# A change to a kernel

A Trainium2 kernel in raw Bass for eight cores. Each change is traced through the code before it is run; then its result is given, and at the end why.

## The inputs

The reference program's inputs, by name, type and shape, before any split over the cores:

~~~text
x: float32 [8, 112, 512]
ctx_2048: float32 [8, 375, 512]
mask_Bx1xSxS2_ff0: float32 [8, 1, 112, 375]
L0_xattn_ln1_scale: float32 [512]
L0_xattn_ln1_offset: float32 [512]
L0_xattn_wq1: float32 [512, 2048]
L0_xattn_bq1: float32 [2048]
L0_xattn_wk1: float32 [512, 2048]
L0_xattn_bk1: float32 [2048]
L0_xattn_wv1: float32 [512, 2048]
L0_xattn_bv1: float32 [2048]
L0_xattn_wo1: float32 [2048, 512]
L0_xattn_bo1: float32 [512]
L0_xattn_bias_k1: float32 [1, 1, 16, 128]
L0_xattn_bias_v1: float32 [1, 1, 16, 128]
L0_xattn_ln2_scale: float32 [512]
L0_xattn_ln2_offset: float32 [512]
L0_xattn_wq2: float32 [512, 2048]
L0_xattn_bq2: float32 [2048]
L0_xattn_wk2: float32 [512, 2048]
L0_xattn_bk2: float32 [2048]
L0_xattn_wv2: float32 [512, 2048]
L0_xattn_bv2: float32 [2048]
L0_xattn_wo2: float32 [2048, 512]
L0_xattn_bo2: float32 [512]
L0_xattn_bias_k2: float32 [1, 1, 16, 128]
L0_xattn_bias_v2: float32 [1, 1, 16, 128]
L0_xattn_ln_mlp_scale: float32 [512]
L0_xattn_ln_mlp_offset: float32 [512]
L0_xattn_w_fc1: float32 [512, 2048]
L0_xattn_b_fc1: float32 [2048]
L0_xattn_w_fc2: float32 [2048, 512]
L0_xattn_b_fc2: float32 [512]
L1_xattn_Wq: float32 [512, 512]
L1_xattn_bq: float32 [512]
L1_xattn_Wk: float32 [512, 128]
L1_xattn_bk: float32 [128]
L1_xattn_Wv: float32 [512, 128]
L1_xattn_bv: float32 [128]
L1_xattn_Wo: float32 [512, 512]
L1_xattn_bo: float32 [512]
L1_xattn_gamma: float32 [512]
L1_xattn_beta: float32 [512]
~~~

## The kernel

This version passes the check below. Parts that the changes do not touch are left out, as marked.

~~~python
from contextlib import ExitStack
import numpy as np
import concourse.bass as bass
from concourse import mybir
from concourse.alu_op_type import AluOpType as ALU
F32 = mybir.dt.float32
F32R = mybir.dt.float32r
ACT = mybir.ActivationFunctionType
AX = mybir.AxisListType
CORES = 8
P = 128
S, D = 112, 512
T = 375
T1 = T + 1
C = D // P
LAYERS = 2
H, HD = 16, 128
HG = 4
G = H // HG
GROUPS = LAYERS * G
TILES = [(0, 128), (128, 128), (256, T1 - 256)]
NT = len(TILES)
F = 2048
MG = F // D
KV, HS = 8, 16
J = 4
PAIRS = KV // 2
ORDER = [2 * p + a for a in range(2) for p in range(PAIRS)]
PICK = HS + PAIRS * P
# ... lines 30 to 34 left out
PASSES = ((0, 0), (0, 1), (1, 0))
RAW = 3
KT = 6
PR = 4
PS = 3
TB = 4
P_BK, P_BV, P_BIASK = (i * LAYERS * H for i in range(3))
# ... lines 42 to 46 left out
BODY_BLOCKS = [
    [("Q", 1), ("O", 0), ("V", 1)],
    [("K", 2), ("Q", 2), ("O", 1), ("V", 2)],
    [("K", 3), ("Q", 3), ("O", 2), ("V", 3)],
    [("K", 4), ("O", 3), ("V", 4), ("Q", 4), ("K", 5)],
    [("Q", 5), ("O", 4), ("V", 5)],
    [("K", 6), ("Q", 6), ("O", 5), ("V", 6)],
    [("K", 7), ("Q", 7), ("O", 6), ("V", 7)],
    [("K1", 0), ("O", 7), ("A", 0), ("A", 1)],
]
FIRST_BLOCKS = [("K", 0), ("Q", 0), ("V", 0), ("K", 1)]
LAST_BLOCKS = [("A", 2), ("A", 3), ("B", 0), ("B", 1), ("B", 2), ("B", 3), ("LQ", 0), ("LO", 0)]
BLOCKS = FIRST_BLOCKS + sum(BODY_BLOCKS, []) + LAST_BLOCKS
BLOCK = {name: b for b, name in enumerate(BLOCKS)}
# ... lines 61 to 70 stand in the diff
    n = NT * k + t
    return n if n < PT_TILES else (n - PT_TILES) % J * NT + (n - PT_TILES) // J
def pt_free(k, t):
    return max(0, (NT * k + t - PT_TILES) // J + 1)
def low_count(name, chunk):
    if name in POOL_BLOCKS:
        return "w_lo_pool", 4 * POOL_BLOCKS.index(name) + chunk + 1
    return "w_lo", 4 * DVE_BLOCKS.index(name) + chunk + 1
def slot_of(name):
    return LAST_SLOT.get(name, SLOT.get(name[0]))
def projections():
    order = [("K", 0, h) for h in range(HG)] + [("Q", 0, 0)] + [("V", 0, i) for i in range(NT)]
    for w in range(GROUPS):
        n = w + 1
        keys = [("K", n, h) for h in range(HG)]
# ... lines 86 to 92 stand in the diff
            order += keys + [("V", n, 0), ("V", n, 1), ("Q", n, 0), ("V", n, 2)]
        else:
            order += keys[:2] + [("Q", n, 0)] + keys[2:]
    return order + [("F", m, 0) for m in range(MG)] + [("Q1", 0, 0)]
NUMBER = {name: n for n, name in enumerate(projections())}
def release(name):
    kind, w = name
    if kind == "K":
        return ("proj_mm", NUMBER["K", w - 1, HG - 1] + 1) if w else None
    if kind == "Q":
        return ("proj_mm", NUMBER["Q", w - 1, 0] + 1) if w else None
    if kind == "V":
        return ("proj_mm", NUMBER["V", w - 1, NT - 1] + 1) if w else None
    if kind == "O":
# ... lines 107 to 114 left out
def build(nc, x_d, ctx_d, mask_d, w_d, wv_d, par_d, pick_d, rows_d, qrow_d, vrow_d, gb_d, out_d):
    st = ExitStack()
    with st:
        def sb(name, shape, dt=F32):
            return st.enter_context(nc.sbuf_tensor(name, shape, dt))
        def sem(name):
            return st.enter_context(nc.semaphore(name))
# ... lines 122 to 126 left out
        bank = [st.enter_context(nc.psum_tensor(f"bank{i}", [P, 512], F32)) for i in range(8)]
        proj, s_ps, t_ps, o_ps, y_ps = bank[0:3], bank[3:5], bank[5], bank[6], bank[7]
# ... lines 129 to 131 left out
        hb_s = sb("hb_s", [P, 2, C, S], F32R)
        ctx_raw = sb("ctx_raw", [P, C * T])
        ctx_in = ctx_raw[:, :].rearrange("p (c t) -> p c t", c=C)
        ctx_s = sb("ctx_s", [P, 2, C, T1], F32R)
# ... lines 136 to 144 left out
        qT_s = sb("qT_s", [P, 2, HG, S], F32R)
        q_sb = sb("q_sb", [S, D])
        q_row = sb("q_row", [S, D])
# ... lines 148 to 152 left out
        pick = sb("pick", [P, PICK], F32R)
        wv_s = sb("wv_s", [P, 2, C * P], F32R)
        v_wide = sb("v_wide", [P, NT, KV, 2 * HS])
# ... lines 156 to 168 left out
        wv_raw = p_all[:, PR * PW:PR * PW + C * P]
        pick_raw = p_all[:, PR * PW + C * P:PR * PW + C * P + PICK]
        kT_flat = kT_s[:, :, :, :].rearrange("p s l t -> p (s l t)")
        kh_all = kT_flat[:, 0:PAIRS * T1].rearrange("p (c t) -> p c t", c=PAIRS)
        qh_all = kT_flat[:, PAIRS * T1:PAIRS * (T1 + J * S)].rearrange("p (c j q) -> p c j q", c=PAIRS, j=J)
        g_s = v_s[:, :, :, :].rearrange("p l i n -> p (l i n)")[:, 0:4 * HG * S].rearrange(
            "p (s l f q) -> p s l f q", s=2, l=2, f=HG)
        f_sb = ctx_raw[0:S, 0:2 * D].rearrange("p (s n) -> p s n", s=2)
        g32 = [wide, hT]
        raw_flat = w_raw[:, :, :].rearrange("p s n -> p (s n)")
        pT1 = [raw_flat[:, i * J * S:(i + 1) * J * S] for i in range(PT_TILES - NT)] + [
            ctx_raw[:, i * J * S:(i + 1) * J * S] for i in range(NT)]
        z_sb = hT
        rz_wide = q_sb[:, :].rearrange("s (j k d) -> s j k d", j=J, k=KV)
# ... lines 183 to 189 stand in the diff
            sem(n) for n in ("x_loaded", "par_loaded", "out_stored", "rows_loaded", "q_row_loaded"))
        ctx_loaded = [sem(f"ctx_loaded{c}") for c in range(C)]
        first_loaded = [sem(f"first_loaded{c}") for c in range(C)]
        w_loaded = [sem(f"w_loaded{i}") for i in range(RAW)]
# ... lines 194 to 199 stand in the diff
        (w_hi, ctx_hi, k_hi, v_hi, exp_done, pt_hi, o_hi, q_hi, ht_act, hb_hi, wv_hi, pick_out, k1_hi, gelu_done,
         o_part, qh_act, exp1, pt1_act, z_out) = (
            sem(n) for n in ("w_hi", "ctx_hi", "k_hi", "v_hi", "exp_done", "pt_hi", "o_hi", "q_hi", "ht_act", "hb_hi",
                             "wv_hi", "pick_out", "k1_hi", "gelu_done", "o_part", "qh_act", "exp1", "pt1_act", "z_out"))
        (w_lo, ctx_lo, proj_out, max_done, z_inv, p_norm, pt_lo, o_add, o_lo, q_lo, y_add, ln_step, hn_out, ht_dve,
         hb_lo, wv_lo, g_hi, g_lo, max1_done, pt1_dve, z1_inv, z_wide, o_norm, fin, k1_lo, qh_dve, half_stats) = (
            sem(n) for n in ("w_lo", "ctx_lo", "proj_out", "max_done", "z_inv", "p_norm", "pt_lo", "o_add", "o_lo",                              "q_lo", "y_add", "ln_step", "hn_out", "ht_dve", "hb_lo", "wv_lo", "g_hi", "g_lo", "max1_done",
                             "pt1_dve", "z1_inv", "z_wide", "o_norm", "fin",
                             "k1_lo", "qh_dve", "half_stats"))
        consts, pool_step, kbias, k_col, root, bo_add, pads, w_lo_pool = (
            sem(n) for n in ("consts", "pool_step", "kbias", "k_col", "root", "bo_add", "pads", "w_lo_pool"))
        by_name = {"proj_mm": proj_mm, "y_mm": y_mm, "fc2_mm": fc2_mm, "w_lo": w_lo, "w_lo_pool": w_lo_pool}
        def wait_low(eng, name, chunk=3):
            s, count = low_count(name, chunk)
            eng.wait_ge(by_name[s], count)
# ... lines 215 to 220 stand in the diff
        @block.sync
        def _(sp):
            w_first = w_d[0].rearrange("p (c n) -> p c n", c=4)
            for c in range(C):
                sp.dma_start(ctx_in[:, c, :], ctx_d[:, c, :]).then_inc(ctx_loaded[c], 16)
                sp.dma_start(w_raw[:, 0, c * D:(c + 1) * D], w_first[:, c, :]).then_inc(first_loaded[c], 16)
# ... lines 227 to 231 left out
            def load_query_row(w):
                if w:
                    sp.wait_ge(proj_out, NUMBER["Q", w - 1, 0] + 1)
                sp.dma_start(q_row[:, :], qrow_d[w:w + 1, :].partition_broadcast(S)).then_inc(q_row_loaded, 16)
            def load(b):
# ... lines 237 to 239 left out
                wait_low(sp, BLOCKS[b - RAW])
# ... lines 241 to 254 left out
            for half in range(2):
                cols = slice(half * D // 2, (half + 1) * D // 2)
                sp.wait_ge(fin, half + 2)
                sp.dma_start(out_d[:, cols], x_sb[:, cols]).then_inc(out_stored, 16)
            sp.wait_ge(out_stored, 32)
        @block.gpsimd
        def _(pool):
            pool.memset(ident[:, :], 0.0).then_inc(pool_step, 1)
            pool.memset(f32(ctx_s[:, :, :, 0:1]), 0.0).then_inc(consts, 1)
# ... lines 264 to 281 left out
            def add_bias_row(i):
                if i == 0:
                    pool.wait_ge(rows_loaded, 16)
                if i < 3:
                    pool.wait_ge(hn_out, i + 1)
                else:
                    pool.wait_ge(ht_mm, 5)
                pool.tensor_tensor(x_sb[:, :], x_sb[:, :], bo[:, i, :], ALU.add).then_inc(bo_add, 1)
# ... lines 290 to 299 stand in the diff
            pool.wait_ge(vbias_loaded, 16)
            pool.tensor_tensor(vbias_in[:, 0, :], vbias_in[:, 0, :], vbias_in[:, 1, :], ALU.subtract).then_inc(pool_step, 1)
            split(("V", 0))
            pool.wait_ge(pool_step, 2)
            pool.tensor_copy(vbias_s[:, 0, :], vbias_in[:, 0, :]).then_inc(pool_step, 1)
            pool.wait_ge(pool_step, 3)
            pool.tensor_tensor(vbias_s[:, 1, :], vbias_in[:, 0, :], f32(vbias_s[:, 0, :]), ALU.subtract).then_inc(pool_step, 1)
            pool.wait_ge(pool_step, 4)
            pool.memset(p_sb[:, 0:PR, T1:PW], 0.0).then_inc(pads, 1)
            add_bias_row(0)
            for w in range(GROUPS):
# ... lines 311 to 317 stand in the diff
                    pool.wait_ge(pick_out, 1)
                    pool.memset(p_sb[:, PR:PS * J, T:PW], 0.0).then_inc(pads, 1)
                    pool.memset(v_wide[:, :, :, :], 0.0).then_inc(pads, 1)
                if w < GROUPS - 1:
                    key_columns(w + 1)
                if w % G == G - 1:
                    inverse_root(w // G + 1)
                    add_bias_row(w // G + 1)
            split(("A", 2))
# ... lines 327 to 333 stand in the diff
        @block.scalar
        def _(act):
            def split(b, c):
                name = BLOCKS[b]
                if b == 0:
                    act.wait_ge(first_loaded[c], 16)
                elif c == 0:
                    act.wait_ge(w_loaded[b % RAW], loads(b))
                    if release(name):
                        s, count = release(name)
                        act.wait_ge(by_name[s], count)
                hi, _, full = weight_parts(name, c)
                act.activation(hi, full, ACT.Copy).then_inc(w_hi, 1)
            def key_hi(w, h):
                n = HG * w + h
                act.wait_ge(proj_mm, NUMBER["K", w, h] + 1)
# ... lines 350 to 352 left out
            def value_hi(w, i):
                rows = TILES[i][1]
                act.wait_ge(proj_mm, NUMBER["V", w, i] + 1)
                after(act, pv_mm, HG * w)
                act.activation(v_s[0:rows, 0, i, :], proj[NUMBER["V", w, i] % 3][0:rows, :], ACT.Copy).then_inc(v_hi, 1)
            def exps(w, h):
                n = HG * w + h
                if n == 0:
                    act.wait_ge(pads, 1)
                act.wait_ge(max_done, n + 1)
                after(act, t_mm, n - PR + 1)
                act.activation(p_sb[:, n % PR, 0:T1], s_ps[n % 2][0:S, 0:T1], ACT.Exp, bias=nmax[:, n % PR:n % PR + 1],
                               accum_out=zsum[:, n % PR:n % PR + 1]).then_inc(exp_done, 1)
            def probs_hi(w, h):
# ... lines 367 to 369 left out
                act.activation(pT_s[:, n % 2, 0, :], t_ps[:, 0:NT * S], ACT.Copy).then_inc(pt_hi, 1)
# ... lines 371 to 376 left out
            def heads_hi(w, pair):
                hs = slice(2 * pair, 2 * pair + 2)
                act.wait_ge(o_add, 2 * w + pair + 1)
                after(act, y_mm, w)
                act.activation(oT_s[:, 0, hs], wide[:, hs, :], ACT.Copy).then_inc(o_hi, 1)
# ... lines 382 to 385 left out
            def input_hi(times):
# ... lines 387 to 390 left out
                for c in range(2):
                    act.activation(hT[:, c, :], t_ps[:, c * S:(c + 1) * S], ACT.Identity, scale=par[:, at + c:at + c + 1],
                                   bias=par[:, at + C + c:at + C + c + 1]).then_inc(ht_act, 1)
                act.wait_ge(ht_act, 2 * (times + 1))
                act.activation(hb_s[:, 0, 0:2, :], hT[:, 0:2, :], ACT.Copy).then_inc(hb_hi, 1)
                act.wait_ge(ht_dve, 2 * (times + 1))
                act.activation(hb_s[:, 0, 2:4, :], hT[:, 2:4, :], ACT.Copy).then_inc(hb_hi, 1)
# ... lines 398 to 409 left out
                def some(first, end):
                    for k in range(first, end):
                        split(base + k // 4, k % 4)
# ... lines 413 to 497 left out
            def keys1_hi(c):
                n = NUMBER["K1", 0, c]
                act.wait_ge(proj_mm, n + 1)
                if c == 0:
                    act.wait_ge(s_mm, HG * GROUPS)
                act.activation(kh_all[:, c, 1:T1], proj[n % 3][:, 1:T1], ACT.Identity,
                               bias=par[:, P_BK1 + c:P_BK1 + c + 1]).then_inc(k1_hi, 1)
            def split_all(name, part=range(4)):
                for c in part:
                    split(BLOCK[name], c)
            def gelus(m):
                act.wait_ge(gt_mm, m + 1)
                after(act, g_lo, m - 1)
                for f in range(HG):
                    act.activation(g32[m % 2][:, f, :], (t_ps, o_ps)[m % 2][:, f * S:(f + 1) * S], ACT.Gelu,
                                   bias=par[:, P_FC1 + HG * m + f:P_FC1 + HG * m + f + 1]).then_inc(gelu_done, 1)
            for c in range(C):
                act.wait_ge(ctx_loaded[c], 16)
                act.activation(ctx_s[:, 0, c, 1:T1], ctx_in[:, c, :], ACT.Copy).then_inc(ctx_hi, 1)
# ... lines 517 to 558 left out
            some(12, 16)
            load_table(0, ACT.Gelu)
            keys1_hi(2)
            split_all(("A", 2))
            input_hi(LAYERS)
# ... lines 564 to 571 stand in the diff
            split_all(("B", 3))
            gelus(3)
            load_table(1, ACT.Exp)
            split_all(("LQ", 0))
            split_all(("LO", 0))
            for half in range(2):
                act.wait_ge(ht_mm, 4 + half)
                act.activation(hb_s[:, 0, 2 * half:2 * half + 2, :], q1_ps[half][:, 0:2 * S].rearrange("p (c q) -> p c q", c=2),
                               ACT.Copy).then_inc(hb_hi, 1)
            for half in range(2):
# ... lines 582 to 591 stand in the diff
                    i = k % PS * J + j
                    act.activation(p_sb[:, i, 0:T], p_sb[:, i, 0:T], ACT.Exp, bias=nmax1[:, i:i + 1], scale=-1.0,
                                   accum_out=zsum1[:, j, ORDER[k]:ORDER[k] + 1]).then_inc(exp1, 1)
            def probs1_out(k, t):
                if (k, t) in PT_ACT:
# ... lines 597 to 605 stand in the diff
            for k in range(KV):
                probs1_out(k, 0)
                if k + 2 < KV:
                    exps1(k + 2, range(0, 3))
                probs1_out(k, 1)
                if k + 2 < KV:
                    exps1(k + 2, range(3, J))
                probs1_out(k, 2)
            act.wait_ge(z_mm, 1)
            act.activation(z_sb[:, :, :], s_ps[0][:, 0:J * S].rearrange("p (j q) -> p j q", j=J), ACT.Copy).then_inc(z_out, 1)
            for half in range(2):
                js = slice(2 * half, 2 * half + 2)
                act.wait_ge(o_norm, half + 1)
                act.activation(oT_s[:, 0, js], wide[:, js, :], ACT.Identity, bias=par[:, P_BV1:P_BV1 + 1]).then_inc(o_hi, 1)
        @block.tensor
        def _(pe):
            done = [0]
            def product(out, pairs, part=None, weight=None):
                for i in part or range(len(pairs)):
                    l, r = pairs[i]
                    if weight:
                        wait_low(pe, weight, i)
                    for k, (a, b) in enumerate(PASSES):
                        mm = pe.matmul(out, l(a), r(b), start=(i == 0 and k == 0),
                                       stop=(i == len(pairs) - 1 and k == len(PASSES) - 1))
                return mm
            def projection(name, rows, cols, pairs, part=None, weight=None):
# ... lines 633 to 636 left out
                mm = product(proj[n % 3][0:rows, 0:cols], pairs, part, weight)
                if part is None or len(pairs) - 1 in part:
                    mm.then_inc(proj_mm, 1)
# ... lines 640 to 644 left out
            def values(w, i, part=None):
                first, rows = TILES[i]
# ... lines 647 to 649 left out
            def from_input(name, block_name, times, part=range(C)):
                for c in part:
                    if c % 2 == 0:
                        pe.wait_ge(hb_lo, 2 * times - 1 + c // 2)
                    projection(name, S, D, [(lambda l, c=c: hb_s[:, l, c, :], lambda l, c=c: weights(block_name, l)[:, c, :])
                                            for c in range(C)], range(c, c + 1), block_name)
            def queries(w, part=range(C)):
                from_input(("Q", w, 0), ("Q", w), w // G + 1, part)
            def queries_turn(w, name):
                pe.wait_ge(proj_out, NUMBER[name] + 1)
                after(pe, pt_lo, HG * w)
                for h in range(HG):
                    mm = pe.transpose(t_ps[:, h * S:(h + 1) * S], q_sb[:, h * P:(h + 1) * P], ident[0:S, 0:S])
                mm.then_inc(qt_mm, 1)
            def scores(w, h):
                n = HG * w + h
                if h == 0:
                    pe.wait_ge(q_lo, w + 1)
                pe.wait_ge(proj_out, NUMBER["K", w, h] + 1)
                pe.wait_ge(k_col, n + 1)
                after(pe, exp_done, n - 1)
                product(s_ps[n % 2][0:S, 0:T1], [(lambda l: qT_s[:, l, h, :], lambda l: kT_s[:, n % KT, l, :])]).then_inc(s_mm, 1)
            def probs_turn(w, h):
# ... lines 673 to 675 left out
                for t in range(NT):
                    mm = pe.transpose(t_ps[:, t * S:(t + 1) * S], p_sb[:, n % PR, t * P:(t + 1) * P], ident[0:S, 0:S])
                mm.then_inc(t_mm, 1)
            def head_out(w, h):
# ... lines 680 to 687 left out
                out, first = pv_ps[h // 2], h % 2 * 2 * S
                for t, (_, r) in enumerate(TILES):
# ... lines 690 to 692 left out
                    mm = pe.matmul(out[:, first:first + S], v_parts[1], pT_s[0:r, n % 2, 0, t * S:(t + 1) * S],
                                   start=False, stop=(t == NT - 1))
                mm.then_inc(pv_mm, 1)
            def project(w, name, part=range(HG)):
                for h in part:
# ... lines 698 to 701 left out
                    mm = product(y_ps[0:S, :], [(lambda l, h=h: oT_s[:, l, h, :], lambda l, h=h: weights(name, l)[:, h, :])
# ... lines 703 to 705 left out
            def turn_input(times, src):
                for c in range(C):
                    mm = pe.transpose((t_ps, y_ps)[c // 2][:, c % 2 * S:(c % 2 + 1) * S], src[:, c * P:(c + 1) * P],
# ... lines 709 to 761 left out
            def body_last(w):
# ... lines 763 to 781 left out
                project(w, ("O", w))
# ... lines 783 to 786 left out
                queries(w + 1)
                values(w + 1, 2, range(0, 3))
                queries_turn(w + 1, ("Q", w + 1, 0))
                values(w + 1, 2, range(3, 4))
            def keys1(c, part=None):
# ... lines 792 to 811 stand in the diff
                pe.wait_ge(proj_out, NUMBER["F", m, 0] + 1)
                after(pe, gelu_done, HG * (m - 1))
                for f in range(HG):
                    mm = pe.transpose((t_ps, o_ps)[m % 2][:, f * S:(f + 1) * S], f_sb[:, m % 2, f * P:(f + 1) * P], ident[0:S, 0:S])
                mm.then_inc(gt_mm, 1)
            def fc2_part(m, f, half):
                cols = slice(half * D // 2, (half + 1) * D // 2)
                for k, (a, b) in enumerate(PASSES):
                    mm = pe.matmul(f2_ps[half][0:S, 0:D // 2], g_s[:, m % 2, a, f, :], weights(("B", m), b)[:, f, cols],
                                   start=(m == 0 and f == 0 and k == 0), stop=(m == MG - 1 and f == HG - 1 and k == 2))
                return mm
            def fc2(m):
                pe.wait_ge(g_lo, m + 1)
                if m < MG - 1:
                    for f in range(HG):
                        wait_low(pe, ("B", m), f)
                        for half in range(2):
                            mm = fc2_part(m, f, half)
                    mm.then_inc(fc2_mm, 1)
                else:
                    for half in range(2):
                        for f in range(HG):
                            wait_low(pe, ("B", m), f)
                            mm = fc2_part(m, f, half)
                        mm.then_inc(fc2_mm, 1)
            pe.wait_ge(consts, 3)
            for c in range(C):
                for k, (a, b) in enumerate(PASSES):
# ... lines 840 to 846 left out
                    for h in range(3):
                        mm = pe.matmul(proj[h][:, 0:T1], weights(("K", 0), a)[:, c, h * P:(h + 1) * P], ctx_s[:, b, c, :],
                                       start=(c + k == 0), stop=(c == C - 1 and k == 2))
                        if c == C - 1 and k == 2:
                            mm.then_inc(proj_mm, 1)
# ... lines 852 to 879 left out
            head_out(w, 2)
            head_out(w, 3)
            keys1(1, range(1, 4))
            project(w, ("O", w))
# ... lines 884 to 895 stand in the diff
            fc2(0)
            fc1_turn(3)
# ... lines 898 to 934 stand in the diff
            def turned_out(k, t):
                if (k, t) in PT_ACT:
                    pe.wait_ge(pt1_act, PT_ACT.index((k, t)) + 1)
                else:
                    pe.wait_ge(pt1_dve, PT_DVE.index((k, t)) + 1)
            def probs1_turn(k, t):
                n = NT * k + t
                if t == 0:
                    pe.wait_ge(exp1, J * (k + 1))
# ... lines 944 to 957 stand in the diff
                for c in range(PAIRS):
                    k = PAIRS * half + c
# ... lines 960 to 973 stand in the diff
                for j in range(J):
                    if k + 2 < KV:
                        scores1(k + 2, j)
                    if j < NT:
                        probs1_turn(k, j)
                    if k == PAIRS + 1 and j == 1:
                        heads1_out(0, 1)
                if k in (PAIRS, PAIRS + 1):
                    heads1_out(0, 2 * (k - PAIRS))
            pe.wait_ge(z_wide, 1)
            for j in range(J):
                mm = pe.transpose(s_ps[0][:, j * S:(j + 1) * S], q_sb[:, j * P:(j + 1) * P], ident[0:S, 0:S])
            mm.then_inc(z_mm, 1)
            for t in range(NT):
                heads1_out(1, t)
            for half in range(2):
                cols = slice(half * D // 2, (half + 1) * D // 2)
                for h in range(HG):
                    if half == 0 and h % 2 == 0:
                        pe.wait_ge(o_lo, 2 * GROUPS + h // 2 + 1)
                    if half == 0 and h == 0:
                        pe.wait_ge(max1_done, J * KV)
                    for l, r in PASSES:
                        if half == 0 and r:
                            wait_low(pe, ("LO", 0), h)
                        mm = pe.matmul(y1_ps[half][0:S, 0:D // 2], oT_s[:, l, h, :], weights(("LO", 0), r)[:, h, cols],
                                       start=(h == 0 and l + r == 0), stop=(h == HG - 1 and l == 1))
                mm.then_inc(y_mm, 1)
        @block.vector
        def _(dve):
# ... lines 1004 to 1006 left out
            def split(b, c):
                if BLOCKS[b] in DVE_BLOCKS:
                    hi, lo, full = weight_parts(BLOCKS[b], c)
                    low(hi, lo, full, w_hi, 4 * b + c + 1, w_lo)
            def key_lo(w, h):
                n = HG * w + h
                dve.wait_ge(k_hi, n + 1)
                dve.scalar_tensor_tensor(kT_s[:, n % KT, 1, 1:T1], proj[NUMBER["K", w, h] % 3][:, 1:T1],
                                         par[:, P_BK + n:P_BK + n + 1], f32(kT_s[:, n % KT, 0, 1:T1]),
                                         ALU.add, ALU.subtract).then_inc(proj_out, 1)
            def value_lo(w, i):
                rows = TILES[i][1]
                low(v_s[0:rows, 0, i, :], v_s[0:rows, 1, i, :], proj[NUMBER["V", w, i] % 3][0:rows, :], v_hi, NT * w + i + 1, proj_out)
            def row_max(w, h):
                n = HG * w + h
                dve.wait_ge(s_mm, n + 1)
                dve.tensor_reduce(nmax[:, n % PR:n % PR + 1], s_ps[n % 2][0:S, 0:T1], AX.X, ALU.max, negate=True).then_inc(max_done, 1)
            def normalise(w, h):
                n = HG * w + h
                dve.wait_ge(exp_done, n + 1)
                dve.reciprocal(rz[:, n % PR:n % PR + 1], zsum[:, n % PR:n % PR + 1]).then_inc(z_inv, 1)
                dve.wait_ge(z_inv, n + 1)
                dve.tensor_scalar(p_sb[:, n % PR, 0:T1], p_sb[:, n % PR, 0:T1], rz[:, n % PR:n % PR + 1], None,
                                  ALU.mult).then_inc(p_norm, 1)
# ... lines 1031 to 1033 left out
            def heads_add(w, pair):
                dve.wait_ge(o_part, 2 * w + pair + 1)
                for h in range(2 * pair, 2 * pair + 2):
                    first, bias = h % 2 * 2 * S, P_BV + HG * w + h
                    ins = dve.scalar_tensor_tensor(wide[:, h, :], pv_ps[pair][:, first:first + S], par[:, bias:bias + 1],
                                                   wide[:, h, :], ALU.add, ALU.add)
                ins.then_inc(o_add, 1)
# ... lines 1041 to 1097 left out
                def some(first, end):
                    for k in range(first, end):
                        split(base + k // 4, k % 4)
                return some
            def split_all(name, part=range(4)):
                for c in part:
                    split(BLOCK[name], c)
# ... lines 1105 to 1208 left out
            def keys1_lo(c):
                n = NUMBER["K1", 0, c]
                dve.wait_ge(k1_hi, c + 1)
                for a in range(2):
                    rows = slice((4 * a + 2) * HS, 4 * (a + 1) * HS)
# ... lines 1214 to 1228 stand in the diff
                dve.tensor_copy(f_sb[:, m % 2, :], proj[NUMBER["F", m, 0] % 3][0:S, :]).then_inc(proj_out, 1)
            def gelu_parts(m):
                after(dve, fc2_mm, m - 1)
                dve.wait_ge(gelu_done, HG * (m + 1))
                dve.tensor_copy(g_s[:, m % 2, 0], g32[m % 2][:, :, :]).then_inc(g_hi, 1)
                low(g_s[:, m % 2, 0], g_s[:, m % 2, 1], g32[m % 2][:, :, :], g_hi, m + 1, g_lo)
            dve.wait_ge(consts, 2)
            for c in range(C):
                low(ctx_s[:, 0, c, 1:T1], ctx_s[:, 1, c, 1:T1], ctx_in[:, c, :], ctx_hi, c + 1, ctx_lo)
                split(0, c)
# ... lines 1239 to 1287 left out
            heads_lo(w, 1)
            keys1_lo(0)
            keys1_lo(1)
            add_out(w, y_mm, w + 1)
            row_stats(LAYERS, EPS0)
# ... lines 1293 to 1309 stand in the diff
            gelu_parts(2)
            split_all(("B", 3))
            gelu_parts(3)
            for half in range(2):
                cols = slice(half * D // 2, (half + 1) * D // 2)
                dve.wait_ge(fc2_mm, MG + half)
                if half == 0:
                    dve.wait_ge(bo_add, 3)
                    dve.wait_ge(y_add, GROUPS)
                dve.tensor_tensor(x_sb[:, cols], x_sb[:, cols], f2_ps[half][0:S, 0:D // 2], ALU.add).then_inc(y_add, 1)
            for half in range(2):
                cs = slice(2 * half, 2 * half + 2)
# ... lines 1322 to 1340 stand in the diff
                    dve.wait_ge(pads, 4)
                after(dve, t1_mm, NT * (k - PS + 1))
                for j in js:
                    i = k % PS * J + j
                    n = J * k + j
                    dve.wait_ge(s1_mm, n + 1)
                    dve.tensor_tensor_reduce(p_sb[:, i, 0:T], s1_ps[n % 3][0:S, 1:T1], mask_sb[:, :], -1.0, 3.4e38,
                                             ALU.add, ALU.min, nmax1[:, i:i + 1]).then_inc(max1_done, 1)
            def probs1_out(k, t):
                if (k, t) in PT_DVE:
# ... lines 1351 to 1360 stand in the diff
                if k == KV - 1:
                    dve.wait_ge(exp1, J * KV)
                    dve.reciprocal(zsum1[:, :, :], zsum1[:, :, :]).then_inc(z1_inv, 1)
                    dve.wait_ge(z1_inv, 1)
                    dve.tensor_copy(rz_wide, zsum1[:, :, :].unsqueeze(3).broadcast_to([S, J, KV, HS])).then_inc(z_wide, 1)
# ... lines 1366 to 1369 left out
                if k + 2 < KV:
                    masked(k + 2, range(2, J))
                probs1_out(k, 2)
            dve.wait_ge(z_out, 1)
            dve.wait_ge(pv1_mm, 2 * NT)
            for half in range(2):
                js = slice(2 * half, 2 * half + 2)
                dve.tensor_tensor(wide[:, js, :], o_ps[:, 2 * half * S:2 * (half + 1) * S].rearrange("p (j q) -> p j q", j=2),
                                  z_sb[:, js, :], ALU.mult).then_inc(o_norm, 1)
            for half in range(2):
                js = slice(2 * half, 2 * half + 2)
                dve.wait_ge(o_hi, 2 * GROUPS + half + 1)
                dve.scalar_tensor_tensor(oT_s[:, 1, js], wide[:, js, :], par[:, P_BV1:P_BV1 + 1], f32(oT_s[:, 0, js]),
                                         ALU.add, ALU.subtract).then_inc(o_lo, 1)
            for half in range(2):
                cols = slice(half * D // 2, (half + 1) * D // 2)
                dve.wait_ge(y_mm, GROUPS + half + 1)
                if half == 0:
                    dve.wait_ge(bo_add, 4)
                    dve.wait_ge(y_add, GROUPS + 2)
                dve.tensor_tensor(x_sb[:, cols], x_sb[:, cols], y1_ps[half][0:S, 0:D // 2], ALU.add).then_inc(y_add, 1)
                dve.wait_ge(y_add, GROUPS + half + 3)
                dve.bn_stats(stats_halves[:, half, :], x_sb[:, cols]).then_inc(half_stats, 1)
# ... lines 1393 to 1396 left out
            dve.tensor_scalar(rstd[:, 0:1], mv[:, 1:2], EPS1, None, ALU.add).then_inc(ln_step, 1)
# ... lines 1398 to 1401 left out
            for half in range(2):
                cols = slice(half * D // 2, (half + 1) * D // 2)
                dve.scalar_tensor_tensor(x_sb[:, cols], x_sb[:, cols], rstd[:, 1:2], gb[:, 1, cols], ALU.mult, ALU.add).then_inc(fin, 1)
def lay_out(a):
# ... lines 1406 to 1431 left out
    pick = np.zeros((PAIRS, 2, HS, PICK), np.float32)
# ... lines 1433 to 1461 left out
~~~

## The check

Each version is built for the chip and then run in the instruction-level simulator with its race detector on. The run must end, and the outputs must be finite and agree with the reference within bounds. A version can fail by a data race, a semaphore race, a deadlock, NaN or inf, wrong values, a read of memory that it has not written, or a refusal by the build. The simulator fills memory that was never written with NaN and refuses most reads of bytes that still belong to an earlier tile.

## Change 1, to the kernel above

~~~diff
--- before.py
+++ after.py
@@ -61,10 +61,15 @@
 SLOT = {"K": 0, "Q": 1, "O": 2, "V": 3}
 LAST_SLOT = {("K1", 0): 0, ("A", 0): 1, ("A", 1): 3, ("A", 2): 2, ("A", 3): 0, ("B", 0): 1, ("B", 1): 3, ("B", 2): 2, ("B", 3): 0,
              ("LQ", 0): 1, ("LO", 0): 3}
-POOL_BLOCKS = [name for name in BLOCKS if name in (("V", 0), ("A", 2), ("B", 1), ("LQ", 0), ("LO", 0)) or name[0] == "O"
+POOL_BLOCKS = [name for name in BLOCKS if name in (("V", 0), ("A", 2), ("LQ", 0), ("LO", 0)) or name[0] == "O"
                or name[0] == "Q" and name[1] % G]
 DVE_BLOCKS = [name for name in BLOCKS if name not in POOL_BLOCKS]
 PT_TILES = 16
+WHOLE = 2
+PICKED = [(0, 0), (1, 0), (0, 1), (1, 1), (2, WHOLE), (3, WHOLE)]
+QH_ACT = [(0, 0), (1, 1), (3, WHOLE)]
+QH_DVE = [(1, 0), (0, 1), (2, WHOLE)]
+PICK_COLS = [slice(0, 2), slice(2, 4), slice(0, 4)]
 PT_ACT = [(k, t) for k in range(KV) for t in range(NT) if t == 0 or t == 2 and k % 4 == 3]
 PT_DVE = [(k, t) for k in range(KV) for t in range(NT) if (k, t) not in PT_ACT]
 def pt_tile(k, t):
@@ -86,7 +91,7 @@
         if w % G:
             order += [("V", w, i) for i in range(NT)]
         if w == GROUPS - 1:
-            order += [("K1", 0, c) for c in range(PAIRS)] + [("V1", 0, 0)]
+            order += [("K1", 0, c) for c in range(PAIRS)]
         elif w % G == 0:
             order += keys[:3] + [("Q", n, 0)] + keys[3:]
         elif w % G == G - 1:
@@ -183,7 +188,9 @@
         pv_ps = (o_ps, y_ps)
         f2_ps = (y_ps, s_ps[0])
         q1_ps = (t_ps, y_ps)
+        q1_out = (proj[NUMBER["Q1", 0, 0] % 3], proj[(NUMBER["Q1", 0, 0] + 1) % 3])
         y1_ps = (y_ps, s_ps[1])
+        v1_ps = (s_ps[1][:, 0:P], o_ps[:, 0:P], o_ps[:, P:2 * P])
         s1_ps = (s_ps[0], s_ps[1], y_ps)
         t1_ps = (proj[0], proj[1], proj[2], t_ps)
         x_loaded, par_loaded, out_stored, rows_loaded, q_row_loaded = (
@@ -194,6 +201,7 @@
         vbias_loaded, wv_loaded, pick_loaded, mask_loaded, gb_loaded = (
             sem(n) for n in ("vbias_loaded", "wv_loaded", "pick_loaded", "mask_loaded", "gb_loaded"))
         v_row = sem("v_row")
+        v1_mm, v1_out = sem("v1_mm"), sem("v1_out")
         proj_mm, qt_mm, s_mm, t_mm, pv_mm, y_mm, ht_mm, gt_mm, fc2_mm, pick_mm, s1_mm, t1_mm, pv1_mm, z_mm = (
             sem(n) for n in ("proj_mm", "qt_mm", "s_mm", "t_mm", "pv_mm", "y_mm", "ht_mm", "gt_mm", "fc2_mm", "pick_mm",
                              "s1_mm", "t1_mm", "pv1_mm", "z_mm"))
@@ -215,6 +223,9 @@
         def weight_parts(name, chunk):
             b, cols = BLOCK[name], slice(chunk * D, (chunk + 1) * D)
             return w_split[:, slot_of(name), 0, cols], w_split[:, slot_of(name), 1, cols], w_raw[:, b % RAW, cols]
+        def pick_out_ps(c, part):
+            n, cols = PICKED.index((c, part)) % TB, PICK_COLS[part]
+            return t1_ps[n][:, 0:(cols.stop - cols.start) * S].rearrange("p (j q) -> p j q", q=S)
         def weights(name, lo):
             return w_split[:, slot_of(name), lo, :].rearrange("p (c n) -> p c n", c=4)
         block = st.enter_context(nc.Block())
@@ -290,10 +301,12 @@
             def value_row(w):
                 pool.wait_ge(proj_out, NUMBER["V", w, 0] + 1)
                 pool.dma_start(f32(v_s[0:1, :, 0, :]), f32(vbias_s[w:w + 1, :, :])).then_inc(v_row, 16)
-            def split(name):
+            def split(name, behind={}):
                 for c in range(4):
                     hi, lo, full = weight_parts(name, c)
                     pool.wait_ge(w_hi, 4 * BLOCK[name] + c + 1)
+                    if c in behind:
+                        pool.wait_ge(p_norm, behind[c])
                     pool.tensor_tensor(lo, full, f32(hi), ALU.subtract).then_inc(w_lo_pool, 1)
             inverse_root(0)
             key_columns(0)
@@ -311,7 +324,7 @@
                 value_row(w)
                 for name in BODY_BLOCKS[w]:
                     if name in POOL_BLOCKS:
-                        split(name)
+                        split(name, {1: HG * w + 2, 3: HG * w + 4} if w == GROUPS - 1 else {})
                 if w == 0:
                     pool.wait_ge(wv_hi, 1)
                     pool.wait_ge(wv_lo, 1)
@@ -327,7 +340,8 @@
             pool.wait_ge(t_mm, HG * GROUPS)
             pool.memset(p_sb[:, 0:PR, T:T1], 0.0).then_inc(pads, 1)
             pool.memset(f32(kh_all[:, :, 0:1]), 0.0).then_inc(pads, 1)
-            for name in (("B", 1), ("LQ", 0), ("LO", 0)):
+            pool.wait_ge(g_lo, MG)
+            for name in (("LQ", 0), ("LO", 0)):
                 split(name)
             add_bias_row(3)
             inverse_root(3)
@@ -564,8 +578,8 @@
             keys1_hi(3)
             split_all(("A", 3))
             split_all(("B", 0))
+            gelus(0)
             split_all(("B", 1))
-            gelus(0)
             gelus(1)
             split_all(("B", 2))
             gelus(2)
@@ -582,10 +596,9 @@
                 act.wait_ge(qt_mm, GROUPS + half + 1)
                 act.activation(qT_s[:, 0, 2 * half:2 * half + 2, :], q1_ps[half][:, 0:2 * S].rearrange("p (j q) -> p j q", j=2),
                                ACT.Copy, scale=SCALE1).then_inc(q_hi, 1)
-            def picked_out(c):
-                act.wait_ge(pick_mm, c + 1)
-                act.activation(qh_all[:, c], t1_ps[c][:, 0:J * S].rearrange("p (j q) -> p j q", j=J), ACT.Copy
-                               ).then_inc(qh_act, 1)
+            def picked_out(c, part):
+                act.wait_ge(pick_mm, PICKED.index((c, part)) + 1)
+                act.activation(qh_all[:, c, PICK_COLS[part]], pick_out_ps(c, part), ACT.Copy).then_inc(qh_act, 1)
             def exps1(k, js):
                 for j in js:
                     act.wait_ge(max1_done, J * k + j + 1)
@@ -597,9 +610,10 @@
                     act.wait_ge(t1_mm, NT * k + t + 1)
                     after(act, pv1_mm, pt_free(k, t))
                     act.activation(pT1[pt_tile(k, t)], t1_ps[(NT * k + t) % TB][:, 0:J * S], ACT.Copy).then_inc(pt1_act, 1)
-            picked_out(0)
-            picked_out(2)
+            picked_out(0, 0)
+            picked_out(1, 1)
             exps1(0, range(J))
+            picked_out(3, WHOLE)
             exps1(1, range(J))
             for name in BLOCKS[-RAW:]:
                 wait_low(act, name)
@@ -792,20 +806,16 @@
                 wk = lambda l, i: weights(("K1", 0), l)[:, i, c * P:(c + 1) * P]
                 projection(("K1", 0, c), P, T1, [(lambda l, i=i: wk(l, i), lambda l, i=i: ctx_s[:, l, i, :]) for i in range(C)],
                            part, ("K1", 0) if c == 0 else None)
-            def values1(tiles):
-                n = NUMBER["V1", 0, 0]
-                if 0 in tiles:
-                    assert n == done[0]
-                    pe.wait_ge(proj_out, n - 2)
+            def values1(t, part=range(C)):
+                rows = P if t < NT - 1 else T - (NT - 1) * P
+                if t == 0 and 0 in part:
                     pe.wait_ge(wv_lo, 1)
-                for t in tiles:
-                    rows = P if t < NT - 1 else T - (NT - 1) * P
-                    mm = product(proj[n % 3][0:rows, t * P:(t + 1) * P], [
-                        (lambda l, c=c: ctx_s[:, l, c, 1 + t * P:1 + t * P + rows],
-                         lambda l, c=c: wv_s[:, l, c * P:(c + 1) * P]) for c in range(C)])
-                if NT - 1 in tiles:
-                    mm.then_inc(proj_mm, 1)
-                    done[0] += 1
+                    pe.wait_ge(exp_done, HG * GROUPS)
+                mm = product(v1_ps[t][0:rows, :], [
+                    (lambda l, c=c: ctx_s[:, l, c, 1 + t * P:1 + t * P + rows],
+                     lambda l, c=c: wv_s[:, l, c * P:(c + 1) * P]) for c in range(C)], part)
+                if C - 1 in part:
+                    mm.then_inc(v1_mm, 1)
             def fc1(m, part=range(C)):
                 from_input(("F", m, 0), ("A", m), LAYERS + 1, part)
             def fc1_turn(m):
@@ -884,12 +894,11 @@
             keys1(2)
             keys1(3)
             turn_normed(LAYERS)
-            values1(range(0, 2))
-            values1(range(2, 3))
+            values1(0)
             fc1(0)
             fc1(1)
+            fc1_turn(0)
             fc1(2)
-            fc1_turn(0)
             fc1_turn(1)
             fc1(3)
             fc1_turn(2)
@@ -898,37 +907,61 @@
             fc2(1)
             fc2(2)
             fc2(3)
-            for half in range(2):
+            def turn_x(half):
                 pe.wait_ge(y_add, GROUPS + half + 1)
                 for c in range(2 * half, 2 * half + 2):
                     mm = pe.transpose(q1_ps[half][:, c % 2 * S:(c % 2 + 1) * S], x_sb[:, c * P:(c + 1) * P], ident[0:S, 0:S])
                 mm.then_inc(ht_mm, 1)
-            from_input(("Q1", 0, 0), ("LQ", 0), LAYERS + 2)
-            for half in range(2):
+            def queries1(half):
+                cols = slice(half * D // 2, (half + 1) * D // 2)
+                for c in range(C):
+                    if half == 0:
+                        if c == 0:
+                            pe.wait_ge(proj_out, NUMBER["Q1", 0, 0])
+                        if c % 2 == 0:
+                            pe.wait_ge(hb_lo, 2 * (LAYERS + 1) + c // 2 + 1)
+                        wait_low(pe, ("LQ", 0), c)
+                    for k, (a, b) in enumerate(PASSES):
+                        mm = pe.matmul(q1_out[half][0:S, 0:D // 2], hb_s[:, a, c, :], weights(("LQ", 0), b)[:, c, cols],
+                                       start=(c + k == 0), stop=(c == C - 1 and k == 2))
+                mm.then_inc(proj_mm, 1)
+            def queries1_turn(half):
                 pe.wait_ge(proj_out, NUMBER["Q1", 0, 0] + half + 1)
                 for j in range(2 * half, 2 * half + 2):
                     mm = pe.transpose(q1_ps[half][:, j % 2 * S:(j % 2 + 1) * S], q_sb[:, j * P:(j + 1) * P], ident[0:S, 0:S])
                 mm.then_inc(qt_mm, 1)
-            def pick_pair(c):
-                pe.wait_ge(q_lo, GROUPS + 2)
-                if c == 0:
+            def picked(c, part):
+                if (c, part) in QH_ACT:
+                    pe.wait_ge(qh_act, QH_ACT.index((c, part)) + 1)
+                else:
+                    pe.wait_ge(qh_dve, QH_DVE.index((c, part)) + 1)
+            def pick_pair(c, part):
+                n = PICKED.index((c, part))
+                if n == 0:
                     pe.wait_ge(pick_out, 1)
-                    pe.wait_ge(proj_out, NUMBER["V1", 0, 0] + 1)
+                    pe.wait_ge(q_lo, GROUPS + 1)
+                    pe.wait_ge(proj_out, NUMBER["Q1", 0, 0] + 2)
+                elif n == 2:
+                    pe.wait_ge(q_lo, GROUPS + 2)
+                elif n >= TB:
+                    picked(*PICKED[n - TB])
                 for l in range(2):
                     first = c * P + HS * (1 - l)
-                    mm = pe.matmul(t1_ps[c][:, 0:J * S], pick[:, first:first + P],
-                                   qT_s[:, l, :, :].rearrange("p j q -> p (j q)"), start=(l == 0), stop=(l == 1))
+                    mm = pe.matmul(pick_out_ps(c, part), pick[:, first:first + P], qT_s[:, l, PICK_COLS[part], :],
+                                   start=(l == 0), stop=(l == 1))
                 mm.then_inc(pick_mm, 1)
-            def picked(c):
-                pe.wait_ge((qh_act, qh_dve)[c % 2], c // 2 + 1)
             def scores1(k, j):
                 c, rows = ORDER[k] // 2, slice(ORDER[k] % 2 * 4 * HS, (ORDER[k] % 2 + 1) * 4 * HS)
                 n = J * k + j
-                if j == 0:
-                    picked(c)
+                if c < 2 and j % 2 == 0:
+                    picked(c, j // 2)
+                elif c >= 2 and j == 0:
+                    picked(c, WHOLE)
                 if n == 0:
                     pe.wait_ge(proj_out, NUMBER["K1", 0, PAIRS - 1] + 1)
                     pe.wait_ge(pads, 5)
+                if n == 1:
+                    pe.wait_ge(v1_out, 1)
                 after(pe, max1_done, n - 2)
                 pe.matmul(s1_ps[n % 3][0:S, 0:T1], qh_all[rows, c, j, :], kh_all[rows, c, :],
                           start=True, stop=True).then_inc(s1_mm, 1)
@@ -944,14 +977,15 @@
                 if n >= TB:
                     turned_out((n - TB) // NT, (n - TB) % NT)
                 else:
-                    picked(n)
+                    for m in range(n, len(PICKED), TB):
+                        picked(*PICKED[m])
                 for j in range(J):
                     mm = pe.transpose(t1_ps[n % TB][:, j * S:(j + 1) * S], p_sb[:, k % PS * J + j, t * P:(t + 1) * P],
                                       ident[0:S, 0:S])
                 mm.then_inc(t1_mm, 1)
             def heads1_out(half, t):
                 if half == 0 and t == 0:
-                    pe.wait_ge(o_add, 2 * GROUPS)
+                    pe.wait_ge(v1_out, NT)
                 for k in range(PAIRS * half, PAIRS * (half + 1)):
                     turned_out(k, t)
                 rows = P if t < NT - 1 else T - (NT - 1) * P
@@ -960,14 +994,26 @@
                     mm = pe.matmul(o_ps[2 * HS * c:2 * HS * (c + 1), 0:J * S], v_wide[0:rows, t, ORDER[k], :],
                                    pT1[pt_tile(k, t)][0:rows, :], start=(half == 0 and t == 0), stop=(half == 1 and t == NT - 1))
                 mm.then_inc(pv1_mm, 1)
-            pick_pair(0)
-            pick_pair(1)
+            turn_x(0)
+            values1(1, range(0, 2))
+            turn_x(1)
+            values1(1, range(2, 4))
+            queries1(0)
+            queries1(1)
+            queries1_turn(0)
+            values1(2, range(0, 2))
+            queries1_turn(1)
+            pick_pair(0, 0)
+            pick_pair(1, 0)
+            values1(2, range(2, 4))
+            pick_pair(0, 1)
             scores1(0, 0)
             scores1(0, 1)
-            pick_pair(2)
+            pick_pair(1, 1)
             scores1(0, 2)
             scores1(0, 3)
-            pick_pair(3)
+            pick_pair(2, WHOLE)
+            pick_pair(3, WHOLE)
             for j in range(J):
                 scores1(1, j)
             for k in range(KV):
@@ -1214,15 +1260,15 @@
                     dve.scalar_tensor_tensor(kh_all[rows, c, 1:T1], proj[n % 3][rows, 1:T1], par[rows, P_BK1 + c:P_BK1 + c + 1],
                                              f32(kh_all[rows, c, 1:T1]), ALU.add, ALU.subtract
                                              ).then_inc((k1_lo, proj_out)[a], 1)
-            def values1_out():
-                dve.wait_ge(pads, 3)
-                dve.wait_ge(proj_mm, NUMBER["V1", 0, 0] + 1)
-                for t in range(NT):
-                    rows = P if t < NT - 1 else T - (NT - 1) * P
-                    for a in range(2):
-                        src = proj[NUMBER["V1", 0, 0] % 3][0:rows, t * P:(t + 1) * P].rearrange("p (c n) -> p c n", c=PAIRS)
-                        ins = dve.tensor_copy(v_wide[0:rows, t, a::2, a * HS:(a + 1) * HS], src[:, :, a * HS:(a + 1) * HS])
-                ins.then_inc(proj_out, 1)
+            def values1_out(t):
+                if t == 0:
+                    dve.wait_ge(pads, 3)
+                dve.wait_ge(v1_mm, t + 1)
+                rows = P if t < NT - 1 else T - (NT - 1) * P
+                src = v1_ps[t][0:rows, :].rearrange("p (c n) -> p c n", c=PAIRS)
+                for a in range(2):
+                    ins = dve.tensor_copy(v_wide[0:rows, t, a::2, a * HS:(a + 1) * HS], src[:, :, a * HS:(a + 1) * HS])
+                ins.then_inc(v1_out, 1)
             def fc1_out(m):
                 dve.wait_ge(proj_mm, NUMBER["F", m, 0] + 1)
                 after(dve, gt_mm, m - 1)
@@ -1293,17 +1339,18 @@
             some(12, 13)
             inverse_deviation(LAYERS)
             normed(LAYERS)
-            some(13, 16)
             keys1_lo(2)
             input_lo(LAYERS)
+            some(13, 16)
             keys1_lo(3)
-            values1_out()
+            values1_out(0)
             fc1_out(0)
             split_all(("A", 3))
             fc1_out(1)
             split_all(("B", 0))
+            gelu_parts(0)
             fc1_out(2)
-            gelu_parts(0)
+            split_all(("B", 1))
             gelu_parts(1)
             fc1_out(3)
             split_all(("B", 2))
@@ -1322,19 +1369,19 @@
                 low(hb_s[:, 0, cs, :], hb_s[:, 1, cs, :], (t_ps, y_ps)[half][:, 0:2 * S].rearrange("p (c q) -> p c q", c=2),
                     hb_hi, 2 * (LAYERS + 1) + half + 1, hb_lo)
             n = NUMBER["Q1", 0, 0]
-            dve.wait_ge(proj_mm, n + 1)
             dve.wait_ge(q_row_loaded, 16 * (GROUPS + 1))
             for half in range(2):
                 cols = slice(half * D // 2, (half + 1) * D // 2)
-                dve.tensor_tensor(q_sb[:, cols], proj[n % 3][0:S, cols], q_row[:, cols], ALU.add).then_inc(proj_out, 1)
+                dve.wait_ge(proj_mm, n + half + 1)
+                dve.tensor_tensor(q_sb[:, cols], q1_out[half][0:S, 0:D // 2], q_row[:, cols], ALU.add).then_inc(proj_out, 1)
             for half in range(2):
                 js = slice(2 * half, 2 * half + 2)
                 dve.wait_ge(q_hi, GROUPS + half + 1)
                 dve.scalar_tensor_tensor(qT_s[:, 1, js, :], q1_ps[half][:, 0:2 * S].rearrange("p (j q) -> p j q", j=2), SCALE1,
                                          f32(qT_s[:, 0, js, :]), ALU.mult, ALU.subtract).then_inc(q_lo, 1)
-            def picked_out(c):
-                dve.wait_ge(pick_mm, c + 1)
-                dve.tensor_copy(qh_all[:, c], t1_ps[c][:, 0:J * S].rearrange("p (j q) -> p j q", j=J)).then_inc(qh_dve, 1)
+            def picked_out(c, part):
+                dve.wait_ge(pick_mm, PICKED.index((c, part)) + 1)
+                dve.tensor_copy(qh_all[:, c, PICK_COLS[part]], pick_out_ps(c, part)).then_inc(qh_dve, 1)
             def masked(k, js):
                 if k == 0:
                     dve.wait_ge(mask_loaded, 16)
@@ -1351,10 +1398,13 @@
                     dve.wait_ge(t1_mm, NT * k + t + 1)
                     after(dve, pv1_mm, pt_free(k, t))
                     dve.tensor_copy(pT1[pt_tile(k, t)], t1_ps[(NT * k + t) % TB][:, 0:J * S]).then_inc(pt1_dve, 1)
-            picked_out(1)
+            picked_out(1, 0)
+            picked_out(0, 1)
             masked(0, range(J))
-            picked_out(3)
+            picked_out(2, WHOLE)
             masked(1, range(J))
+            values1_out(1)
+            values1_out(2)
             for name in BLOCKS[-RAW:]:
                 wait_low(dve, name)
             for k in range(KV):
~~~

### Trace

1. Hunks in order.
- `POOL_BLOCKS` loses `("B", 1)`, so that block moves to `DVE_BLOCKS`. `PICKED`, `QH_ACT`, `QH_DVE` and `PICK_COLS` are new.
- `projections()` drops `("V1", 0, 0)`, so all later numbers fall by one.
- `q1_out` (two proj banks), `v1_ps` (`s_ps[1]` and two parts of `o_ps`), semaphores `v1_mm`, `v1_out`, and helper `pick_out_ps` are added.
- Pool: `split(name, behind)` waits on `p_norm`; a `g_lo` wait stands before LQ/LO.
- ACT: `gelus(0)` moves before B1; the picks are split into parts.
- PE: `values1(t, part)`, an earlier `fc1_turn(0)`, halved Q1, six picks, new waits in `scores1`, `probs1_turn` and `heads1_out`.
- DVE: `values1_out(t)`, order of `keys1_lo(2)`/`input_lo`/`some(13, 16)`, B1 split, halved Q1 addition, picks.

2. Numbers. The first list gives 8; w=0..7 give 5, 8, 8, 11, 5, 8, 8, 7, in total 68. Thus K1 is 64..67, F is 68..71, Q1 is 72. Banks: K1 in proj 1, 2, 0, 1; F in 2, 0, 1, 2; `q1_out` is proj 0 and 1. `keys1_lo` increments `proj_out` once per c and `fc1_out` once, so the count is 72 when Q1 starts. `queries1(0)` waits for exactly 72. The halves bring `proj_mm` to 73 and 74, which DVE awaits as `n + half + 1`, then `proj_out` to 73 and 74. The counts agree.

3. Does the block move break the low counters? `low_count` depends on issue order. DVE issues A1, A3, B0, B1, B2, B3, the order of `DVE_BLOCKS`; Pool issues O7, A2, LQ, LO, the order of `POOL_BLOCKS`. ACT still runs B0, B1, B2, so `w_hi` counts `4 * b + c + 1` hold.

4. Can Pool's `p_norm` waits close a cycle? At w=7 O7 chunk 1 awaits 30 and chunk 3 awaits 32, the total of 8·4 normalisations. O7 lows are needed by `project(w, ("O", w))`, printed after `head_out(w, 3)`, and by the load of A2 three blocks on. A2 is split by ACT after `some(12, 16)`. The exact last-group interleaving is left out, but no printed need for O7 lows precedes `normalise(7, 3)`. No cycle shows.

5. Can the `g_lo` 4 wait on Pool close a cycle? The chain to it: `gelu_parts(3)` needs `gelus(3)`, B3 and `fc2_mm` 2; `fc2(1)` needs B1 lows, now made by DVE. Loads of B1, B2, B3 await A2, A3, B0. A2's Pool split precedes the wait, as do the memsets for `pads` 4 and 5. LQ's load awaits B1 and LO's B2. Nothing before `g_lo` 4 needs LQ or LO.

6. Feed-forward order. PE: fc1(0), fc1(1), turn(0), fc1(2), turn(1), fc1(3), turn(2), fc2(0), turn(3), fc2(1..3). Turn(0) needs `proj_out` 69, from `fc1_out(0)`; DVE precedes it by `values1_out(0)`, whose `v1_mm` 1 PE issued before fc1(0). ACT: B0 (after F0), gelus(0) (after turn(0)), B1, gelus(1). DVE `gelu_parts(0)` awaits gelus(0), then fc1_out(2), then B1 lows. fc1(3) needs proj_out 69; turn(2) needs 71 and `gelu_done` 4. DVE's `gelu_parts(2)` awaits fc2(0), which needs g_lo 1 and B0. All advance. Turn(0)'s overwriting of `t_ps` follows fc1's `hb_lo` waits, hence the input reads.

7. DVE's moved `keys1_lo(2)` awaits `k1_hi` 3. ACT runs `keys1_hi(2)` after A1 without needing the A1 lows; `proj_mm` 67 comes from `keys1(2)`, before `turn_normed`. The A1 lows after `input_lo` delay only the load of B0, which ACT wants after `input_hi`. Closed.

8. `values1(0)` on `s_ps[1]`: `pe.wait_ge(exp_done, HG * GROUPS)` covers the last exponentials, and each followed its `row_max`. It is read by `values1_out(0)`, and `if n == 1: pe.wait_ge(v1_out, 1)` guards `scores1(0, 1)`, the next write of that bank.

9. `values1(1)` writes `o_ps`, last read by gelus(3). PE waited for `g_lo` 4 in fc2(3), which follows `gelu_done` 16. Its two parts have only transposes into `y_ps` between them, so no start flag clears bits in `o_ps`. `values1(2)` starts after tile 1 is complete; the Trainium skill's PSUM page says a start clears bits over the bank but not data, so tile 1's columns survive. Between its parts PE writes `y_ps` and proj 0 and 1.

10. Suspicion: DVE may read tile 1 from `o_ps` while PE writes tile 2 there, since `values1(2)` awaits no `v1_out` 2. The PSUM page makes that same-bank overlap an error. On DVE, however, `values1_out(1)` stands after `masked(1, range(J))`, whose first wait is `s1_mm` 5. PE issues `scores1(1, 0)` after `values1(2, range(2, 4))`, and the skill's TensorE page says matmuls complete in program order. So tile 2 is done before the read. `heads1_out(0, 0)` waits `v1_out` NT = 3, which also covers `v_wide`; its zero fill is covered by `pads` 3 at t=0.

11. The tail of x and Q1. `turn_x(half)` awaits `y_add` 9 and 10, freeing `y_ps` and `s_ps[0]`. `hb_lo` waits are 7 and 8, as input normalisations made 6. `queries1_turn` reuses `t_ps` and `y_ps` after both `hb_lo` values. While DVE reads proj 0, PE writes proj 1, a different bank.

12. Picks. Banks for n=0..5: proj 0, 1, 2, `t_ps`, proj 0, 1. n=0 awaits `q_lo` 9 and `proj_out` 74; it reads columns 0:2 only, as does n=1. n=2 awaits `q_lo` 10, covering columns 2:4, `t_ps` and `y_ps`. n=4 awaits `qh_act` 1, n=5 `qh_dve` 1. Output and moving shapes are both [128, 2, 112] or [128, 4, 112], at most 448 columns, inside a bank. Engine lists match issue: ACT (0,0), (1,1), (3,W); DVE (1,0), (0,1), (2,W).

13. Order of picks against scores: `scores1(0, 2)` needs `qh_dve` 2, issued before `masked(0)`. `scores1(0, 3)` needs `max1_done` 1, available. ACT's (3,W) follows `exps1(0)`, which needs only scores of k=0. DVE's (2,W) follows `masked(0)`, and PE issues that pick after scores1(0, 3). k=1 uses `qh_act` 2; k=2 uses `qh_dve` 3; k=3 `qh_act` 3. No cycle. `probs1_turn` n=0 waits for picks 0 and 4, n=1 for 1 and 5, n=2 and 3 for one each, so each bank is free.

14. Removed waits: `o_add` 16 in `heads1_out` is implied by fc1's `hb_lo`; the V1 `proj_out` wait is replaced by `v1_out`. `add_bias_row(3)` still awaits `ht_mm` 5, set by `turn_x(1)`, before changing `x_sb`.

15. No fault was found. The riskiest access is DVE's read of `o_ps` tile 1, closed by `masked(1, range(J))` standing before `values1_out(1)`. The version is expected to pass; the left-out last-group order is the remaining doubt.

Verdict before the run: it passes the check (chance of passing: 85 in 100).

### Result

The version passed the check. It also gave the right result on a Trainium2 chip.

## Why change 1 passed

A near version failed with a data race:

~~~text
PsumBankConflict: PSUM bank conflict (core 0): PE WRITE(bank0) and the earlier Activation READ(bank0) both use PSUM bank 0, partitions 0-31, and nothing orders them: the earlier instruction is Activation instruction #377 and engine PE is only synchronized with Activation instructions through #376.
Prior Instruction I-1230 : ACT Activation wait:S[pick_mm]>=1 out=[dt.float32r@kT_s_set+1504:[[4512, 128], [1, 224]]] in=[dt.float32@bank0_set:[[512, 128], [1, 224]], 0, 1, 0] func=ActivationFunctionType.Copy  update:S[qh_act]++1
[cut]
~~~

From that version to this one (the hunks that bear on the fault; 5 others are left out):

~~~diff
--- before.py
+++ after.py
@@ -66,7 +66,9 @@
 DVE_BLOCKS = [name for name in BLOCKS if name not in POOL_BLOCKS]
 PT_TILES = 16
-PICKED = [(0, 0), (1, 0), (0, 1), (1, 1), (2, 0), (2, 1), (3, 0), (3, 1)]
-QH_ACT = [(0, 0), (1, 0), (1, 1), (3, 0), (3, 1)]
-QH_DVE = [(0, 1), (2, 0), (2, 1)]
+WHOLE = 2
+PICKED = [(0, 0), (1, 0), (0, 1), (1, 1), (2, WHOLE), (3, WHOLE)]
+QH_ACT = [(0, 0), (1, 1), (3, WHOLE)]
+QH_DVE = [(1, 0), (0, 1), (2, WHOLE)]
+PICK_COLS = [slice(0, 2), slice(2, 4), slice(0, 4)]
 PT_ACT = [(k, t) for k in range(KV) for t in range(NT) if t == 0 or t == 2 and k % 4 == 3]
 PT_DVE = [(k, t) for k in range(KV) for t in range(NT) if (k, t) not in PT_ACT]
@@ -222,4 +224,7 @@
             b, cols = BLOCK[name], slice(chunk * D, (chunk + 1) * D)
             return w_split[:, slot_of(name), 0, cols], w_split[:, slot_of(name), 1, cols], w_raw[:, b % RAW, cols]
+        def pick_out_ps(c, part):
+            n, cols = PICKED.index((c, part)) % TB, PICK_COLS[part]
+            return t1_ps[n][:, 0:(cols.stop - cols.start) * S].rearrange("p (j q) -> p j q", q=S)
         def weights(name, lo):
             return w_split[:, slot_of(name), lo, :].rearrange("p (c n) -> p c n", c=4)
@@ -592,9 +597,7 @@
                 act.activation(qT_s[:, 0, 2 * half:2 * half + 2, :], q1_ps[half][:, 0:2 * S].rearrange("p (j q) -> p j q", j=2),
                                ACT.Copy, scale=SCALE1).then_inc(q_hi, 1)
-            def picked_out(c, half):
-                js = slice(2 * half, 2 * half + 2)
-                act.wait_ge(pick_mm, PICKED.index((c, half)) + 1)
-                act.activation(qh_all[:, c, js], t1_ps[c][:, 2 * half * S:2 * (half + 1) * S].rearrange("p (j q) -> p j q", j=2),
-                               ACT.Copy).then_inc(qh_act, 1)
+            def picked_out(c, part):
+                act.wait_ge(pick_mm, PICKED.index((c, part)) + 1)
+                act.activation(qh_all[:, c, PICK_COLS[part]], pick_out_ps(c, part), ACT.Copy).then_inc(qh_act, 1)
             def exps1(k, js):
                 for j in js:
@@ -930,26 +931,31 @@
                     mm = pe.transpose(q1_ps[half][:, j % 2 * S:(j % 2 + 1) * S], q_sb[:, j * P:(j + 1) * P], ident[0:S, 0:S])
                 mm.then_inc(qt_mm, 1)
-            def pick_pair(c, half):
-                pe.wait_ge(q_lo, GROUPS + half + 1)
-                if c == 0 and half == 0:
+            def picked(c, part):
+                if (c, part) in QH_ACT:
+                    pe.wait_ge(qh_act, QH_ACT.index((c, part)) + 1)
+                else:
+                    pe.wait_ge(qh_dve, QH_DVE.index((c, part)) + 1)
+            def pick_pair(c, part):
+                n = PICKED.index((c, part))
+                if n == 0:
                     pe.wait_ge(pick_out, 1)
-                if half == 0:
+                    pe.wait_ge(q_lo, GROUPS + 1)
                     pe.wait_ge(proj_out, NUMBER["Q1", 0, 0] + 2)
+                elif n == 2:
+                    pe.wait_ge(q_lo, GROUPS + 2)
+                elif n >= TB:
+                    picked(*PICKED[n - TB])
                 for l in range(2):
                     first = c * P + HS * (1 - l)
-                    mm = pe.matmul(t1_ps[c][:, 2 * half * S:2 * (half + 1) * S], pick[:, first:first + P],
-                                   qT_s[:, l, 2 * half:2 * half + 2, :].rearrange("p j q -> p (j q)"),
+                    mm = pe.matmul(pick_out_ps(c, part), pick[:, first:first + P], qT_s[:, l, PICK_COLS[part], :],
                                    start=(l == 0), stop=(l == 1))
                 mm.then_inc(pick_mm, 1)
-            def picked(c, half):
-                if (c, half) in QH_ACT:
-                    pe.wait_ge(qh_act, QH_ACT.index((c, half)) + 1)
-                else:
-                    pe.wait_ge(qh_dve, QH_DVE.index((c, half)) + 1)
             def scores1(k, j):
                 c, rows = ORDER[k] // 2, slice(ORDER[k] % 2 * 4 * HS, (ORDER[k] % 2 + 1) * 4 * HS)
                 n = J * k + j
-                if j % 2 == 0:
+                if c < 2 and j % 2 == 0:
                     picked(c, j // 2)
+                elif c >= 2 and j == 0:
+                    picked(c, WHOLE)
                 if n == 0:
                     pe.wait_ge(proj_out, NUMBER["K1", 0, PAIRS - 1] + 1)
~~~

The easiest place to break is `t1_ps[0]`, the bank `proj[0]`. Pick (0, 0) writes its first 224 columns and ACT copies them out, while PE goes on to pick (0, 1).

The near version placed both halves of a pair in `t1_ps[c]`, at different columns. Its second half waited only for `q_lo`, not for the copy of the first. The message names the earlier side: an ACT Copy with `wait:S[pick_mm]>=1`, reading 224 columns of bank0 and raising `qh_act`. That is `picked_out(0, 0)`. The PE instruction is cut off, but the printed lines leave only pick (0, 1): `scores1(0, 0)` waits for `qh_act` 1, so every PE write after it is ordered behind this copy, and (0, 1) is the only other pick that writes `t1_ps[0]`. Disjoint columns do not help: the PSUM page says two engines on one bank and quadrant collide whatever the address. The message agrees, naming bank 0, partitions 0-31.

Here `n, cols = PICKED.index((c, part)) % TB, PICK_COLS[part]` gives picks 0 to 3 the banks `proj[0]`, `proj[1]`, `proj[2]`, `t_ps`. Pick (0, 1) is n=2, in `proj[2]`. Only n=4 and n=5 return to the bank of an earlier pick, and `picked(*PICKED[n - TB])` makes them wait for `qh_act` 1 and `qh_dve` 1, the copies of (0, 0) and (1, 0).

The trace in hindsight. The forecast was right. Step 12 decided it: it lists the six banks and the waits of n=4 and n=5, though it does not spell out the same-bank hazard that the near version met. Step 15 put the greatest risk at `o_ps` instead; step 10 closes that correctly.

Step 7 is false in "delay only the load of B0": `fc1(1)` also waits for the A1 lows, through `from_input(("F", m, 0), ("A", m), LAYERS + 1, part)`. The conclusion stands.

Step 4 rested on the left-out last-group order, and step 6's `proj_out` 69 for `fc1(3)` on left-out lines of `projection`. The pass settles both doubts for the simulator, and the chip run gave the right result.

To carry over. When a matmul's output is cut into parts that another engine copies out separately, check by PSUM bank, not by column, that each later PE write takes another bank or quadrant, is ordered behind the earlier part's copy by a wait, or is done before that copy starts because the copy stands behind a wait that covers it, as in step 10.
